# A change to a kernel

A Trainium2 kernel in raw Bass. Each change is traced through the code before it is run; then its result is given, and at the end why.

## The inputs

The reference program's inputs, by name, type and shape:

~~~text
x: float32 [4, 96, 64, 64]
L0_conv_ln_g: float32 [2, 96]
L0_conv_ln_b: float32 [2, 96]
L0_conv_in_w: float32 [2, 96, 384]
L0_conv_conv_w: float32 [2, 192, 4]
L0_conv_conv_b: float32 [2, 192]
L0_conv_xproj_w: float32 [2, 192, 38]
L0_conv_dt_w: float32 [2, 6, 192]
L0_conv_dt_b: float32 [2, 192]
L0_conv_A_log: float32 [2, 192, 16]
L0_conv_Dp: float32 [2, 192]
L0_conv_out_w: float32 [2, 192, 96]
L0_conv_gp_w: float32 [96, 96]
L0_conv_gp_b: float32 [96]
L0_conv_fus_w: float32 [96, 192]
L0_conv_fus_b: float32 [96]
L0_conv_bn_g: float32 [96]
L0_conv_bn_b: float32 [96]
L1_conv_in_w_a: float32 [192, 96]
L1_conv_conv_w_a: float32 [96, 1, 3, 3]
L1_conv_conv_b_a: float32 [96]
L1_conv_xproj_w_a: float32 [4, 22, 96]
L1_conv_dt_w_a: float32 [4, 96, 6]
L1_conv_dt_b_a: float32 [4, 96]
L1_conv_A_logs_a: float32 [384, 8]
L1_conv_Ds_a: float32 [384]
L1_conv_ln_g_a: float32 [96]
L1_conv_ln_b_a: float32 [96]
L1_conv_out_w_a: float32 [96, 96]
L1_conv_in_w_b: float32 [192, 96]
L1_conv_conv_w_b: float32 [96, 1, 3, 3]
L1_conv_conv_b_b: float32 [96]
L1_conv_xproj_w_b: float32 [4, 22, 96]
L1_conv_dt_w_b: float32 [4, 96, 6]
L1_conv_dt_b_b: float32 [4, 96]
L1_conv_A_logs_b: float32 [384, 8]
L1_conv_Ds_b: float32 [384]
L1_conv_ln_g_b: float32 [96]
L1_conv_ln_b_b: float32 [96]
L1_conv_out_w_b: float32 [96, 96]
L2_attn_w1: float32 [192, 96]
L2_attn_bn1_gamma: float32 [192]
L2_attn_bn1_beta: float32 [192]
L2_attn_bn1_mean: float32 [192]
L2_attn_bn1_var: float32 [192]
L2_attn_r: float32 [192, 192]
L2_attn_i: float32 [192, 192]
L2_attn_rb: float32 [192]
L2_attn_ib: float32 [192]
L2_attn_w2: float32 [96, 192]
L2_attn_bn2_gamma: float32 [96]
L2_attn_bn2_beta: float32 [96]
L2_attn_bn2_mean: float32 [96]
L2_attn_bn2_var: float32 [96]
L2_ffn_W1: float32 [384, 96]
L2_ffn_b1: float32 [384]
L2_ffn_W2: float32 [96, 384]
L2_ffn_b2: float32 [96]
L3_attn_Wqkv: float32 [96, 288]
L3_attn_bqkv: float32 [288]
L3_attn_Wff: float32 [96, 96]
L3_attn_bff: float32 [96]
L3_ffn_W1: float32 [384, 96]
L3_ffn_b1: float32 [384]
L3_ffn_W2: float32 [96, 384]
L3_ffn_b2: float32 [96]
~~~

## The kernel

This version passes the check below. Parts that the changes do not touch are left out, as marked.

~~~python
from contextlib import ExitStack
import numpy as np
import concourse.bass as bass
from concourse import mybir
F32 = mybir.dt.float32
BF16 = mybir.dt.bfloat16
F16 = mybir.dt.float16
F8 = mybir.dt.float8e5
ALU = mybir.AluOpType
ACT = mybir.ActivationFunctionType
C = 96
B = 4
HW = 64
L = HW * HW
T = 512
UNITS = B * L // T
EXP_LN = "natural_log_exp_and_others"
def wait(eng, semaphore, value):
    if isinstance(value, int) and value <= 0:
        return
    eng.wait_ge(semaphore, value)
class Phase:
    def __init__(self, nc, ctx, name):
        self.nc, self.ctx, self.name = nc, ctx, name
    def sb(self, name, shape, dt=F32):
        return self.ctx.enter_context(self.nc.sbuf_tensor(f"{self.name}_{name}", shape, dt))
    def ps(self, name, shape=(128, T), dt=F32):
# ... lines 28 to 34 stand in the diff
    HB = C // 32
    BLOCKS = 2 * HB
    G = BLOCKS * QUADS
    HG = G // 2
    RING_P = 16
    LAG = 2
    RING_H = 8
# ... lines 42 to 70 stand in the diff
        xres = p.sb("xres", [C, 2, T])
        xm = p.sb("xm", [C, T])
        sq = p.sb("sq", [C, T])
# ... lines 74 to 80 stand in the diff
        sp_ln = p.sb("sp_ln", [C, 2, T])
        sp_relu = p.sb("sp_relu", [C, 2, T])
        delta = p.sb("delta", [C, 2, T])
        du = p.sb("du", [C, 2, 2, T])
        delta_rep = p.sb("delta_rep", [128, 2, BLOCKS, T])
# ... lines 86 to 94 stand in the diff
        u_rep = [p.ps(f"u_rep{k}") for k in range(2)]
# ... lines 96 to 102 stand in the diff
        s_aexp, s_a = p.sem("aexp"), p.sem("a")
        s_xin = [p.sem("xin0"), p.sem("xin1")]
        s_xres = [p.sem("xres0"), p.sem("xres1")]
        s_mean, s_xm, s_sq, s_var = p.sem("mean"), p.sem("xm"), p.sem("sq"), p.sem("var")
        s_ln, s_rstd, s_xh, s_h, s_tail = p.sem("ln"), p.sem("rstd"), p.sem("xh"), p.sem("h"), p.sem("tail")
        s_before = p.sem("before")
        s_xz, s_raw, s_silu = p.sem("xz"), p.sem("raw"), p.sem("silu")
# ... lines 110 to 112 left out
        s_bc, s_bc_out, s_bc_rep = p.sem("bc"), p.sem("bc_out"), p.sem("bc_rep")
        s_du = p.sem("du")
        s_delta = [p.sem("delta0"), p.sem("delta1")]
        s_delta_out, s_rep_d, s_rep_u, s_dA = (
            [p.sem("delta_out0"), p.sem("delta_out1")], [p.sem("rep_d0"), p.sem("rep_d1")], p.sem("rep_u"), p.sem("dA"))
        s_dbx, s_scan, s_prod, s_carry, s_red = (p.sem("dbx"), p.sem("scan"), p.sem("prod"),
                                                 p.sem("carry"), p.sem("red"))
        s_diag = p.sem("diag")
# ... lines 121 to 151 stand in the diff
            def spread_bc(v, landed):
                sp.wait_ge(s_bc_out, landed)
                by_state = bc_rows[v].rearrange("(a n) t -> n a t", n=NB)
                for k in range(NB):
                    sp.dma_start(BC_rep[32 * k:32 * k + 32, v], by_state[k].unsqueeze(0).broadcast_to([32, 2 * QUADS, T])
                                 ).then_inc(s_bc_rep, 16)
            def store_delta(v, half, done):
                sp.wait_ge(s_delta[half], done)
                sp.dma_start(delta_rows[v, half], delta[:, half]).then_inc(s_delta_out[half], 16)
            def spread_delta(v, half, landed):
                sp.wait_ge(s_delta_out[half], landed)
                by_block = delta_rows[v, half].rearrange("(b c) t -> c b t", c=32)
                for k in range(NB):
                    sp.dma_start(delta_rep[32 * k:32 * k + 32, v, HB * half:HB * half + HB], by_block
                                 ).then_inc(s_rep_d[half], 16)
            def spread(v, done, landed):
                store_delta(v, 0, done)
                store_bc(v, done)
                spread_delta(v, 0, landed)
# ... lines 171 to 208 stand in the diff
            def mean(m, v):
                pe.wait_ge(s_xin[v], 16 * (m // 2 + 1) if isinstance(m, int) else 8 * (m - v) + 16)
                wait(pe, s_raw, 4 * m)
                nc.tensor.matmul(pre[0][0:C], centre_w[:], xin[:, v], start=True, stop=True).then_inc(s_mean, 1)
            def var(m, v):
# ... lines 214 to 257 stand in the diff
                    last = nc.tensor.matmul(y[32 * c:32 * c + 32], gather[:],
# ... lines 259 to 345 stand in the diff
            def silus(m, v):
                act.wait_ge(s_raw, 4 * m + 4)
# ... lines 348 to 359 stand in the diff
                nc.scalar.activation(sp_ln[:, half], sp_ln[:, half], ACT.Exp, scale=-1.0).then_inc(s_spe, 1)
                act.wait_ge(s_spe, 2 * m + half + 1)
                nc.scalar.activation(sp_ln[:, half], sp_ln[:, half], ACT.Ln, bias=1.0).then_inc(s_sp, 1)
# ... lines 363 to 367 left out
            def square(m):
# ... lines 369 to 371 left out
                nc.scalar.activation(xm[:], pre[0][0:C], ACT.Copy).then_inc(s_xm, 1)
                nc.scalar.activation(sq[:], pre[0][0:C], ACT.Square).then_inc(s_sq, 1)
            def evict_y(n, half):
                act.wait_ge(s_red, 2 * QUADS * n + QUADS * (half + 1))
                wait(act, s_out, n)
                nc.scalar.activation(ysk[:, half], y[:], ACT.Copy).then_inc(s_ysk, 1)
            def evict_out(n):
# ... lines 379 to 449 stand in the diff
                b, i = divmod(g, QUADS)
                dve.wait_ge(s_rep_u, BLOCKS * n + b + 1)
# ... lines 452 to 458 stand in the diff
                    elif has_next:
                        times_b(n + 1, 1 - u, 0)
                    dve.wait_ge(s_dA, G * n + s + 1)
# ... lines 462 to 468 stand in the diff
            times_b(0, 0, 0)
            bodies(dve, body)
        @block.gpsimd
        def _(pool):
            pool.wait_ge(s_set, 3)
# ... lines 474 to 478 left out
            def add_softplus(m, v, half):
                pool.wait_ge(s_sp, 2 * m + half + 1)
                wait(pool, s_delta_out[half], 16 * m)
                pool.tensor_tensor(delta[:, half], sp_relu[:, half], sp_ln[:, half], ALU.add).then_inc(s_delta[half], 1)
            def input_times_delta(m, v):
                pool.wait_ge(s_delta[0], m + 1)
                pool.wait_ge(s_delta[1], m + 1)
                wait(pool, s_rep_u, BLOCKS * (m - 1))
                pool.tensor_tensor(du[:, v], delta[:], xc[:, v], ALU.mult).then_inc(s_du, 1)
# ... lines 488 to 494 stand in the diff
                    wait(pool, s_red, 2 * QUADS * (n + (s - RING_P) // G) + QUADS * (before // HG) + before % QUADS + 1)
                    if s == 0:
# ... lines 497 to 503 stand in the diff
                    if has_ahead:
                        ahead_step(s, n + 2)
                    if has_next:
                        next_step(s, n + 1, 1 - u)
            def ahead_step(s, m):
                if s == 6:
                    normalise(m)
            def next_step(s, m, v):
                if s == 9:
                    add_softplus(m, v, 0)
                elif s == 11:
                    add_softplus(m, v, 1)
                elif s == 12:
                    input_times_delta(m, v)
            for s in range(G):
                ahead_step(s, 0)
            for s in range(G):
# ... lines 521 to 527 stand in the diff
    with nc.cleanup_on_exit(), ExitStack() as ctx:
        p = Phase(nc, ctx, name)
# ... lines 530 to 540 left out
        bias = p.sb("bias", [C, B])
# ... lines 542 to 544 left out
        scale = p.sb("scale", [C, 1])
# ... lines 546 to 560 left out
        s_w, s_x0, s_m, s_eps = p.sem("w"), [p.sem(f"x0{b}") for b in range(B)], [p.sem(f"m{b}") for b in range(B)], p.sem("eps")
        s_total, s_gp_ps, s_gp, s_b_ps, s_bias = (p.sem("total"), p.sem("gp_ps"), p.sem("gp"), p.sem("b_ps"),
                                                  p.sem("bias"))
        s_mm, s_ob, s_st, s_bn, s_ln, s_rs, s_scale, s_shift = (
            p.sem("mm"), p.sem("ob"), p.sem("st"), p.sem("bn"), p.sem("ln"), p.sem("rs"), p.sem("scale"),
# ... lines 566 to 569 left out
        s_norm, s_frame, s_out, s_zero = p.sem("norm"), p.sem("frame"), p.sem("out"), p.sem("zero")
# ... lines 571 to 680 left out
def ss2d_phase(nc, name, frames_io, x_out, proj_rows, weights, residual):
    N = 8
    D = 4
    NB = 4
    BLOCKS = C // 32
    G = 2 * BLOCKS
    GC = D * G
    R = 6
# ... lines 689 to 691 left out
    ROWS = T // HW
    P2 = HW + 2
    RING_H = 6
    RING_P = 12
    ACC = 5
    RING_A = 4
    with nc.cleanup_on_exit(), ExitStack() as ctx:
        p = Phase(nc, ctx, name)
        w_in, taps, cols, dt_b, ds_k, skip, w_proj, w_out, a_neg = (
            [p.sb(f"{what}{lay}", shape) for lay in range(2)]
            for what, shape in (("w_in", [C, 2 * C]), ("taps", [C, 9, C]), ("cols", [C, 3]), ("dt_b", [C, D]),
                                ("ds_k", [C, D]), ("skip", [C, 1]), ("w_proj", [C, D, C + 2 * N]),
                                ("w_out", [C, C]), ("a_neg", [128, GC])))
        sel = p.sb("sel", [C, BLOCKS, 128])
        gather = p.sb("gather", [128, 32])
        ident = p.sb("ident", [C, C])
# ... lines 708 to 712 left out
        xo = p.sb("xo", [C, ROWS, P2])
        xres = xo[:].rearrange("c y x -> c (y x)")[:, 0:T]
        xc = p.sb("xc", [C, 2 * L])
        Y = p.sb("Y", [C, 2 * L])
        sp_ln = p.sb("sp_ln", [C, T])
        dbc = p.sb("dbc", [C + 2 * N, 2, T])
        du = p.sb("du", [C, D, T])
        delta_rep = p.sb("delta_rep", [128, D, BLOCKS, T])
        BC_rep = p.sb("BC_rep", [128, D, 4, T])
        hs = p.sb("hs", [128, RING_H, T])
        x_dt, w_dt = ([hs[0:R, 2 * lay + v, 0:D * C].rearrange("r (k c) -> r k c", c=C) for lay in range(2)]
                      for v in range(2))
        prod = p.sb("prod", [128, RING_P, T])
        dA = p.sb("dA", [128, 4, T])
        zraw = p.sb("zraw", [C, T])
        carry = p.sb("carry", [128, (CH + 1) * GC])
# ... lines 729 to 733 left out
        pre = [p.ps(f"pre{k}") for k in range(2)]
        s_w1, s_wconv1 = p.sem("w1"), p.sem("wconv1")
        s_w, s_set, s_wconv, s_wd_ps, s_wd, s_aexp, s_a = (
            p.sem("w"), p.sem("set"), p.sem("wconv"), p.sem("wd_ps"), p.sem("wd"), p.sem("aexp"), p.sem("a"))
# ... lines 738 to 740 left out
        s_bc, s_out_rows, s_bc_rep = p.sem("bc"), p.sem("out_rows"), p.sem("bc_rep")
        s_relu, s_zr = p.sem("relu"), p.sem("zr")
        s_rep_d, s_rep_u, s_dA, s_dbx, s_scan, s_prod, s_carry, s_red = (
            p.sem("rep_d"), p.sem("rep_u"), p.sem("dA"), p.sem("dbx"), p.sem("scan"), p.sem("prod"),
            p.sem("carry"), p.sem("red"))
# ... lines 746 to 749 left out
        s_zin, s_z, s_sz, s_yg, s_xres, s_out, s_xo, s_store = (
            p.sem("zin"), p.sem("z"), p.sem("sz"), p.sem("yg"), p.sem("xres"), p.sem("out"), p.sem("xo"),
            p.sem("store"))
# ... lines 753 to 772 left out
        NW1 = 10
        s_diag = p.sem("diag")
        PRE = 3
# ... lines 776 to 800 left out
            def load_weights(lay, done, shared):
                w = weights[lay]
                for dst, src in ((w_in[lay], "in_w"), (taps[lay], "taps"), (cols[lay], "cols"), (dt_b[lay], "dt_b"),
                                 (ds_k[lay], "ds"), (x_dt[lay], "x_dt"), (w_dt[lay], "w_dt"), (w_out[lay], "w_out"),
                                 (a_neg[lay], "a_log")) + shared:
                    sp.dma_start(dst[:], w[src]).then_inc(done, 16)
                sp.dma_start(w_proj[lay][:, :, C:C + 2 * N], w["bc"]).then_inc(done, 16)
# ... lines 808 to 911 left out
            def delta_weights(lay):
                for k in range(D):
                    wait(pe, s_wd, D * lay + k)
                    nc.tensor.matmul(y[:, 0:C], x_dt[lay][:, k], w_dt[lay][:, k], start=True, stop=True
                                     ).then_inc(s_wd_ps, 1)
# ... lines 917 to 921 left out
            def convolve(lay, first, end, v=0, bank=pre[1]):
                for t in range(first, end):
                    dy, dx = divmod(t, 3)
                    last = nc.tensor.matmul(split(bank[0:C]), taps[lay][:, t], slabs[v][:, dy:dy + ROWS, dx:dx + HW],
                                            start=(t == 0), stop=(t == 8))
                if end == 9:
                    last.then_inc(s_conv, 1)
            def project(lay, k, image, r, all_rows):
                if k:
                    pe.wait_ge(s_xc, all_rows)
                nc.tensor.matmul(split(pre[0][0:C + 2 * N]), w_proj[lay][:, k], by_direction(xc, image, r, k),
                                 start=True, stop=True).then_inc(s_dd, 1)
# ... lines 934 to 941 left out
            def project_z(f, lay):
                pe.wait_ge(s_zin, 16 * (f + 1))
                nc.tensor.matmul(split(pre[1][0:C]), w_in[lay][:, C:2 * C], zin[:, :, 1:HW + 1], start=True, stop=True
                                 ).then_inc(s_z, 1)
            def project_out(f, lay):
                pe.wait_ge(s_yg, f + 1)
                if lay == 1:
                    pe.wait_ge(s_xres, 16 * (f - NA + 1))
                    nc.tensor.matmul(pre[1][0:C], ident[:], xres, start=True, stop=False)
                nc.tensor.matmul(pre[1][0:C], w_out[lay][:], xm[:], start=lay == 0, stop=True).then_inc(s_out, 1)
# ... lines 952 to 1088 left out
            def softplus_begin(lay, j, k):
                act.wait_ge(s_dd, j + 1)
                wait(act, s_delta, j)
                nc.scalar.activation(sp_ln[:], pre[0][0:C], ACT.Abs, bias=dt_b[lay][:, k:k + 1]).then_inc(s_spa, 1)
                wait(act, s_out_rows, 16 * (j - 1))
                wait(act, s_du, j - 1)
                nc.scalar.activation(dbc[0:C, k % 2], pre[0][0:C], ACT.Relu, bias=dt_b[lay][:, k:k + 1]).then_inc(s_relu, 1)
# ... lines 1096 to 1110 left out
            def evict_out(f, lay):
                act.wait_ge(s_out, f + 1)
                wait(act, s_store, 16 * f)
                if lay == 0:
                    nc.scalar.activation(xo[:, :, 1:HW + 1], split(pre[1][0:C]), ACT.Copy).then_inc(s_xo, 1)
                else:
                    nc.scalar.activation(xres, pre[1][0:C], ACT.Copy).then_inc(s_xo, 1)
# ... lines 1118 to 1122 left out
            def affine(f, lay):
                act.wait_ge(s_xh, f + 1)
                nc.scalar.activation(xm[:], xm[:], ACT.Identity, bias=cols[lay][:, 2:3], scale=cols[lay][:, 1:2]
                                     ).then_inc(s_yn, 1)
# ... lines 1127 to 1233 left out
            def conv_weights(lay, done):
                nc.vector.reduce_sum(skip[lay][:], ds_k[lay][:], axis=mybir.AxisListType.X)
                for t in range(9):
                    last = nc.vector.tensor_tensor(taps[lay][:, t], w_in[lay][:, 0:C], taps[lay][:, t], ALU.mult)
                last.then_inc(done, 1)
# ... lines 1239 to 1331 left out
            def gate(f):
                pool.wait_ge(s_yn, f + 1)
                pool.wait_ge(s_sz, f + 1)
                pool.tensor_tensor(xm[:], xm[:], zraw[:], ALU.mult).then_inc(s_yg, 1)
# ... lines 1336 to 1371 left out
RING = 4
def skewed(eng, parts):
    def at(t, u):
        for lag, step in parts:
            if not isinstance(t, int) or 0 <= t - lag < UNITS:
                step(t - lag, (u - lag) % RING)
# ... lines 1378 to 1386 left out
class TokenNorm:
    RING = 6
# ... lines 1389 to 1399 left out
        self.s_set = p.sem("lnset")
# ... lines 1401 to 1405 left out
    def later_loads(self, sp, source, first, end=B):
# ... lines 1407 to 1472 left out
def ffn_phase(nc, name, x_in, x_out, w):
    HID = 4 * C
# ... lines 1475 to 1486 left out
        w1 = p.sb("w1", [C, HID])
# ... lines 1488 to 1511 left out
        s_w, s_wq, s_bq, s_set = p.sem("w"), p.sem("wq"), p.sem("bq"), p.sem("set")
# ... lines 1513 to 1516 left out
        s_h8, s_out, s_o16, s_y16, s_res, s_store = (
            p.sem("h8set"), p.sem("out"), p.sem("o16"), p.sem("y16set"), p.sem("res"), p.sem("store"))
# ... lines 1519 to 1652 left out
        s_w, s_ones, s_zero, s_bff = p.sem("w"), p.sem("ones"), p.sem("zero"), p.sem("bff")
# ... lines 1654 to 1656 left out
        s_o, s_res, s_store = p.sem("o"), p.sem("res"), p.sem("store")
# ... lines 1658 to 1777 left out
        self.first = [p.ps(f"first{k}") for k in range(2)]
        self.second = [p.ps(f"second{k}") for k in range(2)]
        self.s_first, self.s_mid = p.sem("first"), p.sem("mid")
        self.s_second, self.s_res = p.sem("second"), p.sem("res")
        self.s_store = [p.sem(f"store{k}") for k in range(2)]
# ... lines 1783 to 1837 left out
        w1 = p.sb("w1", [C + 1, HID2])
# ... lines 1839 to 1844 left out
        scale = p.sb("scale", [C + 1, HID2])
# ... lines 1846 to 1851 left out
        s_w, s_eps, s_ones = p.sem("w"), p.sem("epsset"), p.sem("ones")
# ... lines 1853 to 1926 left out
def fourier_mid_phase(nc, name, spectrum, scratch, w):
    RING = 3
# ... lines 1929 to 1934 left out
        src = p.sb("src", [128, RING, NC8, HID2])
# ... lines 1936 to 1938 left out
        first = [p.ps(f"first{k}") for k in range(4)]
        z_ps = [p.ps(f"z{k}") for k in range(2)]
        second = [p.ps(f"second{k}") for k in range(2)]
        s_w = p.sem("w")
        s_in = [p.sem(f"in{k}") for k in range(RING)]
        s_first, s_mid, s_zps, s_z, s_second, s_res = (p.sem("first"), p.sem("mid"), p.sem("zps"), p.sem("z"),
                                                       p.sem("second"), p.sem("res"))
        s_store = [p.sem(f"store{k}") for k in range(2)]
# ... lines 1947 to 1984 left out
            def project(c, a):
                n = 2 * c + a
                pe.wait_ge(s_mid, PAIRS * c + 2 * a + 2)
                wait(pe, s_z, n - 1)
                for i in range(4):
                    for h in range(2):
                        last = nc.tensor.matmul(z_ps[a][:, i * C:(i + 1) * C], mid[:, c % 2, 2 * a + i // 2, i % 2, h],
                                                w2[:, h], start=(h == 0), stop=(h == 1))
                last.then_inc(s_zps, 1)
# ... lines 1994 to 2039 left out
def fourier_out_phase(nc, name, x_in, x_out, spectrum, w):
    RING = 4
    with nc.cleanup_on_exit(), ExitStack() as ctx:
# ... lines 2043 to 2045 left out
        src = p.sb("src", [128, RING, NC8, C])
# ... lines 2047 to 2050 left out
        scale = p.sb("scale", [C, 1])
# ... lines 2052 to 2055 left out
        s_w, s_eps, s_ln, s_rs, s_scale, s_drop, s_shift = (
# ... lines 2057 to 2060 left out
        s_y_ps, s_o, s_res, s_out = p.sem("yps"), p.sem("oset"), p.sem("res"), p.sem("out")
        block = ctx.enter_context(nc.Block())
        @block.sync
        def _(sp):
            def load(c):
# ... lines 2066 to 2087 left out
        def _(pe):
            pe.wait_ge(s_w, 32)
            for c in range(CHUNKS):
                pe.wait_ge(s_in[c % RING], 16 * (c // RING + 1))
                wait(pe, s_o, c - 3)
                for i in range(NC8):
                    last = nc.tensor.matmul(y_ps[c % 4][0:C, i * HW:(i + 1) * HW], src[:, c % RING, i],
# ... lines 2095 to 2128 left out
def conv_attn_hybrid(nc, x_units, x_images, out, w):
    def scratch(name, *shape):
        return nc.dram_tensor(name, shape, F32, kind="Internal").ap()
    seq = [scratch(f"seq{i}", C, UNITS, T) for i in range(2)]
# ... lines 2133 to 2135 left out
    bc_units = scratch("bc_units", 2, 32, T)
    delta_units = scratch("delta_units", 2, 2, C, T)
# ... lines 2138 to 2145 stand in the diff
    fourier_mid_phase(nc, "fmid", by_n2, by_k1, w["fourier"])
    fourier_out_phase(nc, "fout", lambda b: tokens[0][:, b], lambda b: tokens[1][:, b], by_k1, w["fourier"])
# ... lines 2148 to 2150 left out
def _blocks():
    sel = np.zeros((C, C // 32, 128), np.float32)
    gather = np.zeros((128, 32), np.float32)
# ... lines 2154 to 2158 left out
def _layout(inputs):
# ... lines 2160 to 2162 left out
    for i in range(2):
        q = {k[len("L0_conv_"):]: v[i] for k, v in inputs.items() if k.startswith("L0_conv_") and v.shape[0] == 2}
        xp = q["xproj_w"]
        sel, gather = _blocks()
# ... lines 2167 to 2179 left out
    for s in "ab":
        q = {k[len("L1_conv_"):-2]: v for k, v in inputs.items() if k.startswith("L1_conv_") and k.endswith("_" + s)}
        xp = q["xproj_w"]
        sel, gather = _blocks()
# ... lines 2184 to 2215 left out
def kernel(**inputs):
# ... lines 2217 to 2226 left out
    x_units, x_images = dram("x_units", units), dram("x_images", images)
    weights = {phase: {k: dram(f"in_{phase}_{k}", a) for k, a in w.items()} for phase, w in phases.items()}
# ... lines 2229 to 2232 left out
~~~

## The check

Each version is built for the chip and then run in the instruction-level simulator with its race detector on. The run must end, and the outputs must be finite and agree with the reference within bounds. A version can fail by a data race, a semaphore race, a deadlock, NaN or inf, wrong values, a read of memory that it has not written, or a refusal by the build. The simulator fills memory that was never written with NaN and refuses most reads of bytes that still belong to an earlier tile.

## Change 1, to the kernel above

~~~diff
--- before.py
+++ after.py
@@ -28,7 +28,7 @@
         return self.ctx.enter_context(self.nc.psum_tensor(f"{self.name}_{name}", list(shape), dt))
     def sem(self, name):
         return self.nc.alloc_semaphore(f"{self.name}_{name}")
-def mamba_phase(nc, name, x_in, x_out, bc_rows, delta_rows, w):
+def mamba_phase(nc, name, x_layers, bc_rows, delta_rows, weights):
     N = 16
     NB = 4
     QUADS = N // NB
@@ -42,29 +42,20 @@
     RING_A = 6
     R = 6
     K = 4
+    NU = 2 * UNITS
+    SLOTS = 2 * B
     with nc.cleanup_on_exit(), ExitStack() as ctx:
         p = Phase(nc, ctx, name)
-        w_in = p.sb("w_in", [C, 4 * C])
-        taps = p.sb("taps", [C, K, 2 * C])
-        w_conv = p.sb("w_conv", [C, K, 2 * C])
-        conv_b = p.sb("conv_b", [C, 2])
-        dt_b = p.sb("dt_b", [C, 2])
-        skip = p.sb("skip", [C, 2])
-        ln_g = p.sb("ln_g", [C, 1])
-        ln_b = p.sb("ln_b", [C, 1])
-        w_bc = p.sb("w_bc", [C, 2, 2 * N])
-        x_dt = p.sb("x_dt", [R, 2 * C])
-        w_dt = p.sb("w_dt", [R, 2 * C])
-        w_proj = p.sb("w_proj", [C, 2, 2 * C + 2 * N])
-        w_out = p.sb("w_out", [C, 2, C])
-        a_log = p.sb("a_log", [128, G])
-        a_exp = p.sb("a_exp", [128, G])
-        a_neg = p.sb("a_neg", [128, G])
+        w_in, w_conv, conv_b, dt_b, skip, ln_g, ln_b, w_proj, w_out, a_neg, skip_w = (
+            [p.sb(f"{what}{lay}", shape) for lay in range(2)]
+            for what, shape in (("w_in", [C, 4 * C]), ("w_conv", [C, K, 2 * C]), ("conv_b", [C, 2]), ("dt_b", [C, 2]),
+                                ("skip", [C, 2]), ("ln_g", [C, 1]), ("ln_b", [C, 1]),
+                                ("w_proj", [C, 2, 2 * C + 2 * N]), ("w_out", [C, 2, C]), ("a_neg", [128, G]),
+                                ("skip_w", [C, 2, C])))
         sel = p.sb("sel", [C, HB, 128])
         gather = p.sb("gather", [128, 32])
         ident = p.sb("ident", [C, C])
         centre_w = p.sb("centre_w", [C, C])
-        skip_w = p.sb("skip_w", [C, 2, C])
         mean_w = p.sb("mean_w", [C, C])
         eps = p.sb("eps", [C, 1])
         xin = p.sb("xin", [C, 2, T])
@@ -74,7 +65,7 @@
         rstd = p.sb("rstd", [C, T])
         xh = p.sb("xh", [C, T])
         h = p.sb("h", [C, K - 1 + T])
-        tails = p.sb("tails", [C, UNITS + B, K - 1])
+        tails = p.sb("tails", [C, 2 * (UNITS + B), K - 1])
         raw = p.sb("raw", [C, 4, T])
         xz = p.sb("xz", [C, 2, 4, T])
         xc, sz = xz[:, :, 0:2], xz[:, :, 2:4]
@@ -86,9 +77,10 @@
         bc = p.sb("bc", [2 * N, T])
         BC_rep = p.sb("BC_rep", [128, 2, 2 * QUADS, T])
         hs = p.sb("hs", [128, RING_H, T])
+        x_dt, w_dt = ([hs[0:R, 2 * lay + v, 0:2 * C] for lay in range(2)] for v in range(2))
         prod = p.sb("prod", [128, RING_P, T])
         dA = p.sb("dA", [128, RING_A, T])
-        carry = p.sb("carry", [128, (UNITS + B) * G])
+        carry = p.sb("carry", [128, (SLOTS + 1) * G])
         ysk = p.sb("ysk", [C, 2, T])
         xo = p.sb("xo", [C, T])
         out_ps = p.ps("out_ps", (C, T))
@@ -96,7 +88,7 @@
         dbx = [p.ps(f"dbx{k}") for k in range(2)]
         y = p.ps("y", (C, T))
         pre = [p.ps(f"pre{k}") for k in range(2)]
-        s_w = p.sem("w")
+        s_w, s_w1, s_wconv1 = p.sem("w"), p.sem("w1"), p.sem("wconv1")
         s_set = p.sem("set")
         s_wconv = p.sem("wconv")
         s_wd_ps, s_wd = p.sem("wd_ps"), p.sem("wd")
@@ -121,31 +113,36 @@
         s_ysk, s_yg, s_out, s_xo, s_store = (p.sem("ysk"), p.sem("yg"), p.sem("out"), p.sem("xo"),
                                              p.sem("store"))
         NW = 15
+        NW1 = 12
         def dbx_bank(g):
             b, i = divmod(g, QUADS)
             return (u_rep if i == QUADS - 1 else dbx)[(b if i == QUADS - 1 else b + i) % 2]
         def bodies(eng, body):
-            body(0, 0, True, True)
-            body(1, 1, True, True)
-            with eng.Fori(1, UNITS // 2 - 2) as i:
-                body(2 * i, 0, True, True)
-                body(2 * i + 1, 1, True, True)
-            for n in range(UNITS - 4, UNITS):
-                body(n, n % 2, n + 1 < UNITS, n + 2 < UNITS)
+            def at(n):
+                body(n, n % 2, [m // UNITS if 0 <= m < NU else None for m in (n - 1, n, n + 1, n + 2, n + 3)])
+            for n in range(2):
+                at(n)
+            for first, end, lay in ((2, UNITS - 4, 0), (UNITS + 2, NU - 4, 1)):
+                with eng.Fori(first // 2, end // 2) as i:
+                    body(2 * i, 0, [lay] * 5)
+                    body(2 * i + 1, 1, [lay] * 5)
+                for n in range(end, min(end + 6, NU)):
+                    at(n)
         block = ctx.enter_context(nc.Block())
         @block.sync
         def _(sp):
-            for dst, src in (
-                (w_in[:], w["in_w"]), (taps[:], w["taps"]),
-            ):
-                sp.dma_start(dst, src).then_inc(s_w, 16)
-            for dst, src in ((conv_b, "conv_b"), (dt_b, "dt_b"), (skip, "skip"), (ln_g, "ln_g"), (ln_b, "ln_b"),
-                             (x_dt, "x_dt"), (w_dt, "w_dt"), (w_out, "w_out"), (a_log, "a_log"),
-                             (sel, "sel"), (gather, "gather"), (ident, "ident"),
-                             (w_bc, "bc")):
-                sp.dma_start(dst[:], w[src]).then_inc(s_w, 16)
-            sp.dma_start(xin[:, 0], x_in[:, 0]).then_inc(s_xin[0], 16)
-            sp.dma_start(xin[:, 1], x_in[:, 1]).then_inc(s_xin[1], 16)
+            def load_weights(lay, done, shared):
+                w = weights[lay]
+                for dst, src in ((w_in[lay], "in_w"), (w_conv[lay], "taps"), (conv_b[lay], "conv_b"), (dt_b[lay], "dt_b"),
+                                 (skip[lay], "skip"), (ln_g[lay], "ln_g"), (ln_b[lay], "ln_b"), (x_dt[lay], "x_dt"),
+                                 (w_dt[lay], "w_dt"), (w_out[lay], "w_out"), (a_neg[lay], "a_log")) + shared:
+                    sp.dma_start(dst[:], w[src]).then_inc(done, 16)
+                sp.dma_start(w_proj[lay][:, :, 2 * C:2 * C + 2 * N], w["bc"]).then_inc(done, 16)
+            load_weights(0, s_w, ((sel, "sel"), (gather, "gather"), (ident, "ident")))
+            x_first = x_layers[0]
+            sp.dma_start(xin[:, 0], x_first[:, 0]).then_inc(s_xin[0], 16)
+            sp.dma_start(xin[:, 1], x_first[:, 1]).then_inc(s_xin[1], 16)
+            load_weights(1, s_w1, ())
             def store_bc(v, done):
                 sp.wait_ge(s_bc, done)
                 sp.dma_start(bc_rows[v], bc[:]).then_inc(s_bc_out, 16)
@@ -171,38 +168,43 @@
                 spread_bc(v, landed)
                 store_delta(v, 1, done)
                 spread_delta(v, 1, landed)
-            def body(n, u, has_next, has_ahead):
-                load, last, read, done, landed = (sp.snap(v) for v in (n + 3, n - 1, n + 2, n + 2, 16 * n + 32))
-                now = sp.snap(n)
-                if not (isinstance(n, int) and n + 3 >= UNITS):
+            def body(n, u, lays):
+                prev, lay, nxt, _, after = lays
+                read, done, landed, now = (sp.snap(v) for v in (n + 2, n + 2, 16 * n + 32, n))
+                own, = (sp.snap(v) for v in (n - UNITS * lay,))
+                if after is not None:
+                    load = sp.snap(n + 3 - UNITS * after)
                     wait(sp, s_mean, read)
-                    sp.dma_start(xin[:, 1 - u], x_in[:, bass.ds(load, 1)].rearrange("c a t -> c (a t)")
+                    sp.dma_start(xin[:, 1 - u], x_layers[after][:, bass.ds(load, 1)].rearrange("c a t -> c (a t)")
                                  ).then_inc(s_xin[1 - u], 16)
-                wait(sp, s_out, last)
-                sp.dma_start(xres[:, u], x_in[:, bass.ds(now, 1)].rearrange("c a t -> c (a t)")
+                if prev is not None:
+                    sp.wait_ge(s_out, now)
+                sp.dma_start(xres[:, u], x_layers[lay][:, bass.ds(own, 1)].rearrange("c a t -> c (a t)")
                              ).then_inc(s_xres[u], 16)
-                if not (isinstance(n, int) and n == 0):
+                if prev is not None:
+                    last = sp.snap(n - 1 - UNITS * prev)
                     wait(sp, s_xo, now)
-                    sp.dma_start(x_out[:, bass.ds(last, 1)].rearrange("c a t -> c (a t)"), xo[:]
+                    sp.dma_start(x_layers[prev + 1][:, bass.ds(last, 1)].rearrange("c a t -> c (a t)"), xo[:]
                                  ).then_inc(s_store, 16)
-                if has_next:
+                if nxt is not None:
                     spread(1 - u, done, landed)
             sp.wait_ge(s_mean, 1)
-            sp.dma_start(xin[:, 0], x_in[:, 2]).then_inc(s_xin[0], 16)
+            sp.dma_start(xin[:, 0], x_first[:, 2]).then_inc(s_xin[0], 16)
             spread(0, 1, 16)
             bodies(sp, body)
-            sp.wait_ge(s_xo, UNITS)
-            sp.dma_start(x_out[:, UNITS - 1], xo[:]).then_inc(s_store, 16)
-            sp.wait_ge(s_store, 16 * UNITS)
+            sp.wait_ge(s_xo, NU)
+            sp.dma_start(x_layers[2][:, UNITS - 1], xo[:]).then_inc(s_store, 16)
+            sp.wait_ge(s_store, 16 * NU)
         @block.tensor
         def _(pe):
             pe.wait_ge(s_w, 16 * NW)
-            for half in range(2):
-                if half:
-                    pe.wait_ge(s_wd, 1)
-                nc.tensor.matmul(y[:, 0:2 * C], x_dt[:, half * C:half * C + C], w_dt[:],
-                                 start=True, stop=True).then_inc(s_wd_ps, 1)
-            pe.wait_ge(s_set, 4)
+            def delta_weights(lay):
+                for half in range(2):
+                    wait(pe, s_wd, 2 * lay + half)
+                    nc.tensor.matmul(y[:, 0:2 * C], x_dt[lay][:, half * C:half * C + C], w_dt[lay],
+                                     start=True, stop=True).then_inc(s_wd_ps, 1)
+            delta_weights(0)
+            pe.wait_ge(s_set, 3)
             pe.wait_ge(s_diag, 3)
             pe.wait_ge(s_wconv, 1)
             pe.wait_ge(s_wd, 2)
@@ -214,44 +216,44 @@
                 pe.wait_ge(s_sq, m + 1)
                 pe.wait_ge(s_xm, m + 1)
                 nc.tensor.matmul(pre[0][0:C], mean_w[:], sq[:], start=True, stop=True).then_inc(s_var, 1)
-            def convolve(m, j, k):
+            def convolve(lay, m, j, k):
                 if k == 0:
                     pe.wait_ge(s_h, m + 1)
                     pe.wait_ge(s_before, m + 1)
                     wait(pe, (s_relu, s_bc)[j], (2 * m - 1, m)[j])
-                mm = nc.tensor.matmul(pre[1 - j][0:C], w_conv[:, k, j * C:j * C + C], h[:, k:k + T],
+                mm = nc.tensor.matmul(pre[1 - j][0:C], w_conv[lay][:, k, j * C:j * C + C], h[:, k:k + T],
                                       start=(k == 0), stop=(k == K - 1))
                 if k == K - 1:
                     mm.then_inc(s_xz, 1)
-            def project_z(m, j):
+            def project_z(lay, m, j):
                 pe.wait_ge(s_raw, 4 * m + j + 1)
-                nc.tensor.matmul(pre[1 - j][0:C], w_in[:, (2 + j) * C:(3 + j) * C], h[:, K - 1:K - 1 + T],
+                nc.tensor.matmul(pre[1 - j][0:C], w_in[lay][:, (2 + j) * C:(3 + j) * C], h[:, K - 1:K - 1 + T],
                                  start=True, stop=True).then_inc(s_xz, 1)
-            def project(m, v, half, has_ahead=False):
+            def project(lay, m, v, half, has_ahead=False):
                 pe.wait_ge(s_silu, m + 1)
                 if half and has_ahead:
                     pe.wait_ge(s_ln, m + 2)
                 at, wide = (C, C + 2 * N) if half else (0, C)
                 for kh in range(2):
-                    last = nc.tensor.matmul(pre[1 - half][0:wide], w_proj[:, kh, at:at + wide],
+                    last = nc.tensor.matmul(pre[1 - half][0:wide], w_proj[lay][:, kh, at:at + wide],
                                             xc[:, v, kh], start=(kh == 0), stop=(kh == 1))
                 last.then_inc(s_dd, 1)
-            def project_out(n, u, kh):
+            def project_out(lay, n, u, kh):
                 if kh == 0:
                     wait(pe, s_xo, n)
                     pe.wait_ge(s_xres[u], 16 * (n // 2 + 1) if isinstance(n, int) else 8 * (n - u) + 16)
                     nc.tensor.matmul(out_ps[:], ident[:], xres[:, u], start=True, stop=False)
                 pe.wait_ge(s_yg, 2 * n + kh + 1)
-                mm = nc.tensor.matmul(out_ps[:], w_out[:, kh], ysk[:, kh], start=False, stop=(kh == 1))
+                mm = nc.tensor.matmul(out_ps[:], w_out[lay][:, kh], ysk[:, kh], start=False, stop=(kh == 1))
                 if kh == 1:
                     mm.then_inc(s_out, 1)
             def rep_input(v, b):
                 nc.tensor.matmul(u_rep[b % 2][:], sel[:, b % HB], du[:, v, b // HB], start=True, stop=True
                                  ).then_inc(s_rep_u, 1)
-            def sum_quad(n, u, half, i):
+            def sum_quad(lay, n, u, half, i):
                 if i == 0:
                     wait(pe, s_ysk, 2 * n + half)
-                    nc.tensor.matmul(y[:], skip_w[:, half], xc[:, u, half], start=True, stop=False)
+                    nc.tensor.matmul(y[:], skip_w[lay][:, half], xc[:, u, half], start=True, stop=False)
                 g = HG * half + QUADS * (HB - 1) + i
                 pe.wait_ge(s_prod, G * n + g + 1)
                 for c in range(HB):
@@ -259,87 +261,97 @@
                                             prod[:, (G * u + HG * half + QUADS * c + i) % RING_P],
                                             start=False, stop=(i == QUADS - 1))
                 last.then_inc(s_red, 1)
-            def next_step(s, m, v, has_ahead):
+            def next_step(s, lay, m, v, has_ahead):
                 if s == 7:
-                    project(m, v, 0)
-                    project(m, v, 1, has_ahead)
-            def ahead_step(s, m, v):
+                    project(lay, m, v, 0)
+                    project(lay, m, v, 1, has_ahead)
+            def ahead_step(s, lay, m, v):
                 if s == 2:
                     mean(m, v)
                 elif s == 5:
                     var(m, v)
                 elif 14 <= s < 22:
-                    convolve(m, (s - 14) // K, (s - 14) % K)
+                    convolve(lay, m, (s - 14) // K, (s - 14) % K)
                 elif s >= 22:
-                    project_z(m, s - 22)
-            def body(n, u, has_next, has_ahead):
+                    project_z(lay, m, s - 22)
+            def body(n, u, lays):
+                prev, lay, nxt, ahead, _ = lays
+                has_next, has_ahead = nxt is not None, ahead is not None
                 for s in range(G):
                     b = s // QUADS
                     if has_next:
-                        next_step(s, n + 1, 1 - u, has_ahead)
+                        next_step(s, nxt, n + 1, 1 - u, has_ahead)
                     if s % QUADS == QUADS - 1 and (b + 2 < BLOCKS or has_next):
                         if b + 2 == BLOCKS:
                             pe.wait_ge(s_du, n + 2)
                         pe.wait_ge(s_scan, G * n + s + 1)
                         rep_input(u if b + 2 < BLOCKS else 1 - u, (b + 2) % BLOCKS)
                     if has_ahead:
-                        ahead_step(s, n + 2, u)
-                    if s == 6 and not (isinstance(n, int) and n == 0):
-                        project_out(n - 1, 1 - u, 0)
-                        project_out(n - 1, 1 - u, 1)
+                        ahead_step(s, ahead, n + 2, u)
+                    if s == 6 and prev is not None:
+                        project_out(prev, n - 1, 1 - u, 0)
+                        project_out(prev, n - 1, 1 - u, 1)
                     at = s - LAG - QUADS * (HB - 1)
                     if at >= 0 and at % HG < QUADS:
-                        sum_quad(n, u, at // HG, at % HG)
-                    elif at + G - HG < QUADS and not (isinstance(n, int) and n == 0):
-                        sum_quad(n - 1, 1 - u, 1, at + G - HG)
+                        sum_quad(lay, n, u, at // HG, at % HG)
+                    elif at + G - HG < QUADS and prev is not None:
+                        sum_quad(prev, n - 1, 1 - u, 1, at + G - HG)
             for s in range(G):
-                ahead_step(s, 0, 0)
+                ahead_step(s, 0, 0, 0)
             for s in range(G):
-                ahead_step(s, 1, 1)
-                next_step(s, 0, 0, True)
+                ahead_step(s, 0, 1, 1)
+                next_step(s, 0, 0, 0, True)
+            pe.wait_ge(s_w1, 16 * NW1)
+            delta_weights(1)
+            pe.wait_ge(s_wconv1, 1)
+            pe.wait_ge(s_wd, 4)
+            pe.wait_ge(s_diag, 5)
             pe.wait_ge(s_du, 1)
             for b in range(2):
                 rep_input(0, b)
             bodies(pe, body)
             for i in range(QUADS - LAG, QUADS):
-                sum_quad(UNITS - 1, 1, 1, i)
-            project_out(UNITS - 1, 1, 0)
-            project_out(UNITS - 1, 1, 1)
+                sum_quad(1, NU - 1, 1, 1, i)
+            project_out(1, NU - 1, 1, 0)
+            project_out(1, NU - 1, 1, 1)
         @block.scalar
         def _(act):
             act.wait_ge(s_w, 16 * NW)
             nc.scalar.preload_act_table_set(EXP_LN)
-            nc.scalar.activation(a_exp[:], a_log[:], ACT.Exp).then_inc(s_aexp, 1)
-            act.wait_ge(s_aexp, 1)
-            nc.scalar.mul(a_neg[:], a_exp[:], -1.0).then_inc(s_a, 1)
-            for half in range(2):
-                act.wait_ge(s_wd_ps, half + 1)
-                nc.scalar.activation(w_proj[:, half, 0:2 * C], y[:, 0:2 * C], ACT.Copy).then_inc(s_wd, 1)
+            def layer_weights(lay):
+                nc.scalar.activation(a_neg[lay][:], a_neg[lay][:], ACT.Exp).then_inc(s_aexp, 1)
+                act.wait_ge(s_aexp, lay + 1)
+                nc.scalar.mul(a_neg[lay][:], a_neg[lay][:], -1.0).then_inc(s_a, 1)
+                for half in range(2):
+                    nc.scalar.activation(skip_w[lay][:, half], ident[:], ACT.Copy, scale=skip[lay][:, half:half + 1]
+                                         ).then_inc(s_diag, 1)
+                for half in range(2):
+                    act.wait_ge(s_wd_ps, 2 * lay + half + 1)
+                    nc.scalar.activation(w_proj[lay][:, half, 0:2 * C], y[:, 0:2 * C], ACT.Copy).then_inc(s_wd, 1)
+                act.wait_ge(s_a, lay + 1)
+            layer_weights(0)
             act.wait_ge(s_set, 3)
-            act.wait_ge(s_a, 1)
-            for half in range(2):
-                nc.scalar.activation(skip_w[:, half], ident[:], ACT.Copy, scale=skip[:, half:half + 1]).then_inc(s_diag, 1)
             def rsqrt(m):
                 act.wait_ge(s_var, m + 1)
                 wait(act, s_xh, m)
                 nc.scalar.activation(rstd[:], pre[0][0:C], ACT.Ln, bias=eps[:]).then_inc(s_ln, 1)
                 act.wait_ge(s_ln, m + 1)
                 nc.scalar.activation(rstd[:], rstd[:], ACT.Exp, scale=-0.5).then_inc(s_rstd, 1)
-            def affine(m):
+            def affine(lay, m):
                 wait(act, s_xz, 4 * m)
                 wait(act, s_tail, m - B + 1)
-                nc.scalar.activation(h[:, 0:K - 1], tails[:, bass.ds(m, 1)].rearrange("c a k -> c (a k)"), ACT.Copy
+                nc.scalar.activation(h[:, 0:K - 1], tails[:, bass.ds(m + B * lay, 1)].rearrange("c a k -> c (a k)"), ACT.Copy
                                      ).then_inc(s_before, 1)
                 act.wait_ge(s_xh, m + 1)
-                nc.scalar.activation(h[:, K - 1:K - 1 + T], xh[:], ACT.Identity, bias=ln_b[:], scale=ln_g[:]
+                nc.scalar.activation(h[:, K - 1:K - 1 + T], xh[:], ACT.Identity, bias=ln_b[lay][:], scale=ln_g[lay][:]
                                      ).then_inc(s_h, 1)
-                nc.scalar.activation(tails[:, bass.ds(m + B, 1)].rearrange("c a k -> c (a k)"), xh[:, T - K + 1:T],
-                                     ACT.Identity, bias=ln_b[:], scale=ln_g[:]).then_inc(s_tail, 1)
-            def to_raw(m, j):
+                nc.scalar.activation(tails[:, bass.ds(m + B * lay + B, 1)].rearrange("c a k -> c (a k)"), xh[:, T - K + 1:T],
+                                     ACT.Identity, bias=ln_b[lay][:], scale=ln_g[lay][:]).then_inc(s_tail, 1)
+            def to_raw(lay, m, j):
                 act.wait_ge(s_xz, 4 * m + j + 1)
                 wait(act, s_silu, m)
                 if j < 2:
-                    nc.scalar.activation(raw[:, j], pre[1 - j][0:C], ACT.Identity, bias=conv_b[:, j:j + 1]
+                    nc.scalar.activation(raw[:, j], pre[1 - j][0:C], ACT.Identity, bias=conv_b[lay][:, j:j + 1]
                                          ).then_inc(s_raw, 1)
                 else:
                     nc.scalar.activation(raw[:, j], pre[3 - j][0:C], ACT.Copy).then_inc(s_raw, 1)
@@ -348,12 +360,12 @@
                 wait(act, s_yg, 2 * (m - 1))
                 nc.scalar.activation(xz[:, v], raw[:], ACT.Silu).then_inc(s_silu, 1)
                 nc.scalar.preload_act_table_set(EXP_LN)
-            def softplus_begin(m, half):
+            def softplus_begin(lay, m, half):
                 act.wait_ge(s_dd, 2 * m + half + 1)
                 wait(act, s_delta[half], m)
-                nc.scalar.activation(sp_ln[:, half], pre[1 - half][0:C], ACT.Abs, bias=dt_b[:, half:half + 1]
+                nc.scalar.activation(sp_ln[:, half], pre[1 - half][0:C], ACT.Abs, bias=dt_b[lay][:, half:half + 1]
                                      ).then_inc(s_spa, 1)
-                nc.scalar.activation(sp_relu[:, half], pre[1 - half][0:C], ACT.Relu, bias=dt_b[:, half:half + 1]
+                nc.scalar.activation(sp_relu[:, half], pre[1 - half][0:C], ACT.Relu, bias=dt_b[lay][:, half:half + 1]
                                      ).then_inc(s_relu, 1)
             def softplus_end(m, half):
                 act.wait_ge(s_spa, 2 * m + half + 1)
@@ -379,71 +391,84 @@
                 act.wait_ge(s_out, n + 1)
                 wait(act, s_store, 16 * n)
                 nc.scalar.activation(xo[:], out_ps[:], ACT.Copy).then_inc(s_xo, 1)
-            def next_step(s, m, v):
+            def next_step(s, lay, m, v):
                 if 2 <= s < 5 and not (s == 2 and isinstance(m, int) and m == 1):
-                    to_raw(m, s - 1)
+                    to_raw(lay, m, s - 1)
                 elif s == 10:
                     silus(m, v)
                 elif s == 13:
-                    softplus_begin(m, 0)
+                    softplus_begin(lay, m, 0)
                     softplus_end(m, 0)
                 elif s == 14:
-                    softplus_begin(m, 1)
+                    softplus_begin(lay, m, 1)
                     copy_bc(m)
                 elif s == 15:
                     softplus_end(m, 1)
-            def ahead_step(s, m):
+            def ahead_step(s, lay, m):
                 if s == 7:
                     square(m)
                 elif s == 9:
                     rsqrt(m)
                 elif s == 16:
-                    affine(m)
+                    affine(lay, m)
                 elif s == 22:
-                    to_raw(m, 0)
-            def body(n, u, has_next, has_ahead):
+                    to_raw(lay, m, 0)
+            def body(n, u, lays):
+                prev, lay, nxt, ahead, _ = lays
+                has_next, has_ahead = nxt is not None, ahead is not None
+                split = UNITS - B
+                last_of_layer = isinstance(n, int) and split <= n < UNITS
+                to, = (act.snap(v) for v in (SLOTS * G if last_of_layer else (n + B) % SLOTS * G,))
+                if prev is not None:
+                    last = isinstance(n, int) and split <= n - 1 < UNITS
+                    to_before, = (act.snap(v) for v in (SLOTS * G if last else (n - 1 + B) % SLOTS * G,))
                 for s in range(G):
                     if s in (0, HG):
                         act.wait_ge(s_rep_d[s // HG], 64 * n + 64)
                     wait(act, s_scan, G * n + s - RING_A + 1)
-                    nc.scalar.activation(dA[:, s % RING_A], delta_rep[:, u, s // QUADS], ACT.Exp, scale=a_neg[:, s:s + 1]
+                    nc.scalar.activation(dA[:, s % RING_A], delta_rep[:, u, s // QUADS], ACT.Exp, scale=a_neg[lay][:, s:s + 1]
                                          ).then_inc(s_dA, 1)
-                    if s >= RING_A or not (isinstance(n, int) and n == 0):
-                        at = G * (n + B) + s - RING_A
+                    if s >= RING_A or prev is not None:
+                        at = to + s - RING_A if s >= RING_A else to_before + G + s - RING_A
                         nc.scalar.activation(carry[:, bass.ds(at, 1)], hs[:, (s - RING_A) % RING_H, T - 1:T], ACT.Copy
                                              ).then_inc(s_carry, 1)
                     if has_ahead:
-                        ahead_step(s, n + 2)
+                        ahead_step(s, ahead, n + 2)
                     if has_next:
-                        next_step(s, n + 1, 1 - u)
-                    if s == 6 and not (isinstance(n, int) and n == 0):
+                        next_step(s, nxt, n + 1, 1 - u)
+                    if s == 6 and prev is not None:
                         evict_y(n - 1, 1)
                     if s == 19:
                         evict_y(n, 0)
-                    if s == 12 and not (isinstance(n, int) and n == 0):
+                    if s == 12 and prev is not None:
                         evict_out(n - 1)
             for s in range(G):
-                ahead_step(s, 0)
+                ahead_step(s, 0, 0)
             for s in range(G):
-                ahead_step(s, 1)
-                next_step(s, 0, 0)
-            to_raw(1, 1)
+                ahead_step(s, 0, 1)
+                next_step(s, 0, 0, 0)
+            to_raw(0, 1, 1)
+            act.wait_ge(s_w1, 16 * NW1)
+            layer_weights(1)
             bodies(act, body)
-            evict_y(UNITS - 1, 1)
-            evict_out(UNITS - 1)
+            evict_y(NU - 1, 1)
+            evict_out(NU - 1)
         @block.vector
         def _(dve):
             nc.vector.memset(mean_w[:], 1.0 / C).then_inc(s_set, 1)
             nc.vector.memset(eps[:], 1e-5).then_inc(s_set, 1)
-            nc.vector.memset(carry[:, 0:B * G], 0.0)
-            nc.vector.memset(tails[:, 0:B], 0.0).then_inc(s_set, 1)
+            nc.vector.memset(carry[:], 0.0)
+            nc.vector.memset(tails[:], 0.0).then_inc(s_set, 1)
             dve.wait_ge(s_set, 3)
             dve.wait_ge(s_w, 16 * NW)
-            nc.vector.tensor_copy(w_proj[:, :, 2 * C:2 * C + 2 * N], w_bc[:]).then_inc(s_set, 1)
             nc.vector.tensor_tensor(centre_w[:], ident[:], mean_w[:], ALU.subtract).then_inc(s_diag, 1)
-            for k in range(K):
-                last = nc.vector.tensor_tensor(w_conv[:, k], w_in[:, 0:2 * C], taps[:, k], ALU.mult)
-            last.then_inc(s_wconv, 1)
+            def conv_weights(lay, done):
+                for k in range(K):
+                    last = nc.vector.tensor_tensor(w_conv[lay][:, k], w_in[lay][:, 0:2 * C], w_conv[lay][:, k], ALU.mult)
+                last.then_inc(done, 1)
+            conv_weights(0, s_wconv)
+            dve.wait_ge(s_w1, 16 * NW1)
+            conv_weights(1, s_wconv1)
             def times_b(n, v, g):
                 if g == 0:
                     dve.wait_ge(s_bc_rep, 64 * n + 64)
@@ -452,7 +477,11 @@
                 if i < QUADS - 1:
                     wait(dve, s_scan, G * n + g - (2, 2, 1)[i])
                 nc.vector.tensor_tensor(dbx_bank(g)[:], u_rep[b % 2][:], BC_rep[:, v, i], ALU.mult).then_inc(s_dbx, 1)
-            def body(n, u, has_next, has_ahead):
+            def body(n, u, lays):
+                has_next = lays[2] is not None
+                at_first, = (dve.snap(v) for v in (n % SLOTS * G,))
+                if isinstance(n, int) and n == UNITS - B:
+                    nc.vector.memset(carry[:, UNITS % SLOTS * G:(UNITS % SLOTS + B) * G], 0.0)
                 for s in range(G):
                     if s + 1 < G:
                         times_b(n, u, s + 1)
@@ -462,7 +491,7 @@
                     dve.wait_ge(s_dbx, G * n + s + 1)
                     wait(dve, s_prod, G * n + s - RING_H + 1)
                     wait(dve, s_carry, G * n + s - RING_H + 1)
-                    at = G * n + s
+                    at = at_first + s
                     nc.vector.tensor_tensor_scan(hs[:, s % RING_H], dA[:, s % RING_A],
                                                  dbx_bank(s)[:], carry[:, bass.ds(at, 1)], op0=ALU.mult, op1=ALU.add
                                                  ).then_inc(s_scan, 1)
@@ -488,7 +517,9 @@
             def gate(n, u, half):
                 pool.wait_ge(s_ysk, 2 * n + half + 1)
                 pool.tensor_tensor(ysk[:, half], ysk[:, half], sz[:, u, half], ALU.mult).then_inc(s_yg, 1)
-            def body(n, u, has_next, has_ahead):
+            def body(n, u, lays):
+                prev, _, nxt, ahead, _ = lays
+                has_next, has_ahead = nxt is not None, ahead is not None
                 for s in range(G):
                     pool.wait_ge(s_scan, G * n + s + 1)
                     before = (s - RING_P) % G
@@ -497,7 +528,7 @@
                         pool.wait_ge(s_bc_rep, 64 * n + 64)
                     pool.tensor_tensor(prod[:, (G * u + s) % RING_P], hs[:, s % RING_H], BC_rep[:, u, QUADS + s % QUADS],
                                        ALU.mult).then_inc(s_prod, 1)
-                    if s == 3 and not (isinstance(n, int) and n == 0):
+                    if s == 3 and prev is not None:
                         gate(n - 1, 1 - u, 1)
                     if s == 18:
                         gate(n, u, 0)
@@ -521,7 +552,7 @@
                 ahead_step(s, 1)
                 next_step(s, 0, 0)
             bodies(pool, body)
-            gate(UNITS - 1, 1, 1)
+            gate(NU - 1, 1, 1)
 def fusion_phase(nc, name, x_orig, mamba, x_res, x_norm, w):
     CH = L // T
     P2 = HW + 2
@@ -2138,8 +2169,7 @@
     tokens = [scratch(f"tokens{i}", C, B, L) for i in range(4)]
     by_n2 = scratch("by_n2", B, 2 * HW, HW, HID2)
     by_k1 = scratch("by_k1", B, 2 * HW, HW, C)
-    mamba_phase(nc, "mamba0", x_units, seq[0], bc_units, delta_units, w["mamba0"])
-    mamba_phase(nc, "mamba1", seq[0], seq[1], bc_units, delta_units, w["mamba1"])
+    mamba_phase(nc, "mamba", (x_units, *seq), bc_units, delta_units, (w["mamba0"], w["mamba1"]))
     fusion_phase(nc, "fusion", x_images, seq[1], hybrid, frames_io[:, 0:B], w["fusion"])
     ss2d_phase(nc, "scan", frames_io, tokens[0], proj_rows, (w["scan_a"], w["scan_b"]), hybrid)
     fourier_in_phase(nc, "fin", lambda b: tokens[0][:, b], by_n2, w["fourier"])
~~~

### Trace

1. Hunks in order.
- Signature: `x_layers`, `weights` for two layers.
- `NU = 64`, `SLOTS = 8`; weight tiles per layer; `taps`, `w_bc`, `a_log`, `a_exp` go.
- `tails` doubles to 72 slots.
- `x_dt`, `w_dt` become views of `hs[0:R, 2*lay+v]`; `carry` becomes 9*G = 216 columns.
- New `s_w1`, `s_wconv1`, `NW1 = 12`; `bodies` runs 64 units with `lays`.
- SP: `load_weights`; loads and stores through `x_layers`; `xres` now waits `s_out >= now`.
- PE: `delta_weights(lay)`; `s_set` wait 4 to 3; layer 1 setup after the prologue.
- ACT: `layer_weights` (in-place `a_neg`), `tails` index, `to`/`to_before` ring into `carry`.
- DVE: whole memsets, in-place `conv_weights`, `at_first`, a new `carry` memset at n = 28.
- Pool: `prev` tests only. The caller makes one call.

2. Counts. UNITS = 32, QUADS = 4, HB = 3, BLOCKS = 6, G = 24. Layer 0 issues 11 + 3 + 1 = 15 DMAs, equal to NW. Layer 1 issues 12, equal to NW1. `s_set` has three printed increments, and PE, ACT, DVE and Pool wait for 3. `s_diag` reaches 3 after `centre_w` and two `skip_w[0]`, then 5. Its fourth increment lies behind ACT's prologue, which needs PE past `s_diag >= 3`, so the value 3 has one meaning.

3. Loop cover. Static 0, 1; loop i = 1..13 gives 2..27; static 28..33; loop i = 17..29 gives 34..59; static 60..63. At n = 27, n+3 = 30 is layer 0; at n = 34, n-1 = 33 is layer 1; at n = 59, n+3 = 62 < 64. `[lay] * 5` is right in both loops.

4. Does layer 1 setup deadlock? PE `delta_weights(1)` waits `s_wd >= 2`, then 3. ACT reaches `layer_weights(1)` after `to_raw(0, 1, 1)`, which needs `s_xz >= 6` from PE's prologue, already issued. DVE `conv_weights(1)` needs only `s_w1`. PE then waits `s_wd >= 4`, so `y` is drained before the first `sum_quad`. No cycle.

5. Are the `hs` aliases overwritten early? Slots 0..3, partitions 0..5, start partition 0, are read by `delta_weights`. The first scan into `hs[:, 0]` waits `s_dbx`, which follows `s_rep_u >= 1`. `rep_input(0, 0)` comes after `pe.wait_ge(s_wd, 4)`, which follows all four `s_wd_ps` completions. That chain orders the reads before the scan.

6. In-place `a_neg`. Exp, `act.wait_ge(s_aexp, lay + 1)`, mul, `act.wait_ge(s_a, lay + 1)`: ordered. In `w_proj`, the DMA fills columns 192..223 and ACT fills 0..191, which are disjoint; PE reads after `s_w`/`s_w1` and `s_wd`.

7. DRAM between layers. Body 29 loads unit 0 of `seq[0]` (`after = 1`, load = 0), stored in body 1. `evict_out(m)` waits `s_store >= 16*m`, and SP waited `s_xo >= 28` in body 28, so stores 0..26 have landed. Body n loads unit n-29 and knows stores up to n-3. The `xres` loads (own = n-32) are covered likewise.

8. `tails`. Layer 0 reads 0..31 and writes 4..35. Layer 1, m = 32..63, reads 36..67 and writes 40..71. Slots 36..39 are only memset, so layer 1 starts from zeros; 71 < 72. Reader m needs writer m-4, and `wait(act, s_tail, m - B + 1)` gives that.

9. `carry` ring values. Unit n reads slot n % 8 and its result goes to slot (n+4) % 8. Units 28..31 write to dump slot 8 (columns 192..215), and `to_before` follows at n = 29..32. Units 32..35 read slots 0..3, columns 0..95, which the memset at n = 28 clears: `UNITS % SLOTS * G` = 0 to 96. The top index is 192 + 24 + 5 - 6 = 215, in range. The indexing is consistent.

10. Ring reuse. Unit n's write to slot (n+4) % 8 overwrites what scan n-4 read. The copy follows `wait(act, s_scan, G*n + s - RING_A + 1)`, which covers all scans of n-4. The read by unit n+4 follows `wait(dve, s_carry, G*n + s - RING_H + 1)`, far beyond the count of unit n's copies.

11. The new memset against ACT. Slots 0..3 were last written for units 20..23. Unit 23's last six columns are copied in ACT body 24, `s_carry` counts up to 24*24 = 576. DVE in body 27 waited `s_carry >= 648 + 23 - 7 = 664`. Later ACT writes to slot 0 come from unit 36. Both sides are ordered by those waits.

12. The new memset against DVE's own scans. Is the last read of slot 3 finished before the memset writes it? Unit 27 reads slot 27 % 8 = 3, columns 72..95; its last scan, s = 23, reads `carry[:, 95]`. Body 28 begins with `nc.vector.memset(carry[:, 0:96], 0.0)`. It carries no wait and no increment.
- The waits DVE has passed by then: at s = 23 of body 27, `times_b(28, 0, 0)` waits `s_scan >= 672 + 0 - 2 = 670`, so scans with index up to 669, that is s = 21.
- `s_prod` and `s_carry` reach back RING_H = 8 scans. `s_dA >= 672` implies ACT saw `s_scan >= 648 + 23 - 5 = 666`. `s_rep_u >= 169` is the increment PE issued in body 27 at s = 19, after `s_scan >= 668`.
- Scans s = 22 and s = 23, reading columns 94 and 95, are therefore not known complete when the memset issues directly behind them.
- Lines 462 to 468 are printed: the scan is the last instruction of the step, and no wait follows it.

13. Does queue order close it? The Trainium skill, "PSUM — Partial Sum Buffer", calls the VectorE queue strict FIFO, which is issue order. The Trainium skill, "VectorE: DVE Perf Modes", says the drain between two DVE ops is a start-to-start gap and no visibility fence, and that an instruction not held starts before earlier ones finish. The memset writes SBUF from quadrant 0, as the scan's output does, so it is not held. On a same-engine write after read in particular, the Trainium skill does not say. The code itself guards the same pattern by semaphore: `wait(dve, s_scan, G * n + g - (2, 2, 1)[i])` protects a `dbx` bank read by an earlier scan on this engine. The memset has no such line, so columns 94 and 95 have a read and a write with no semaphore between them.

14. The later read of the zeros. Unit 32 reads column 0 four bodies later. The memset increments nothing, so its completion is implied through later DVE instructions, such as the scans counted on `s_scan`; this is a weaker point than step 12.

15. Space. The second layer adds roughly 1.5 + 3 + 1.75 + 0.75 + 0.75 KiB. Removed are `taps` (3 KiB), `x_dt`/`w_dt` (1.5 KiB) and 2.5 KiB of `carry`. Net growth is small. PSUM is unchanged. The `%` on a loop register goes through `snap`; its lowering is not printed.

16. Weighing. Counts, aliases, DRAM hand-over and ring indices close on printed waits. The open item is the memset at n = 28 over `carry[:, 94:96]`, issued behind scans 670 and 671 without a wait on `s_scan >= 672`. It occurs on every schedule, at the end of layer 0. The forecast is a data race there, with doubt over whether same-engine order alone is accepted for a write after a read.

Verdict before the run: it fails with a data race (chance of passing: 36 in 100).

### Result

The version failed with a data race.

~~~text
RaceCondition: Single-core race (core 0)
WRITE(mamba_carry) without proper synchronization with prior op READ(mamba_carry) which is DVE instruction #1356, but this WRITE is only synchronized with DVE instructions through #1355.
Prior Instruction I-6620 : DVE TensorScalarPtr out=[dt.float32@mamba_hs_set+3072:[[4096, 128], [1, 512]]] in=[dt.float32@mamba_dA_set+2048:[[3072, 128], [1, 512]], dt.float32@mamba_carry_set:R[DVE_tmp_6625][[216, 128], [1, 1]], dt.float32@mamba_dbx1_set:[[512, 128], [1, 512]]] op0=AluOpType.mult reverse0=False op1=AluOpType.add reverse1=False apply_transpose=False is_tensor_scalar_addr=False is_scalar_tensor_tensor=True is_tensor_tensor_scan=True negate_second_output=False  update:S[mamba_scan]++1
Current Instruction I-6660 : DVE Memset out=[dt.float32@mamba_carry_set:[[216, 128], [1, 96]]] mode=Const constant=0 
~~~

## Trying a fix

Step 12 found it. The message's WRITE is the n = 28 memset of 96 columns. Its prior READ, DVE instruction #1356, takes one column through a register; by step 12 that is scan 671 reading column 95. The repair is to supply a completion wait for that scan before the memset.

~~~diff
--- before.py
+++ after.py
@@ -482,4 +482,5 @@
                 at_first, = (dve.snap(v) for v in (n % SLOTS * G,))
                 if isinstance(n, int) and n == UNITS - B:
+                    dve.wait_ge(s_scan, G * n)
                     nc.vector.memset(carry[:, UNITS % SLOTS * G:(UNITS % SLOTS + B) * G], 0.0)
                 for s in range(G):
~~~

At n = 28 the wait asks for s_scan >= 672, which all scans 0..671 reach; they are queued earlier and need nothing behind the wait, so no deadlock arises. Units 32..35 read the zeros long after scans behind the memset have been waited for. No count or space changes. The remaining risk is a second fault at the layer hand-over, in bodies 29 to 35 or the second loop, hidden by the first stop. Chance of passing: 87 in 100.

The patched version passed the check.

The run confirms that `dve.wait_ge(s_scan, G * n)` suffices for the check; the patched version was not run on a chip. The wait cures the fault, covering scans 670 and 671, and gives up starting the memset behind them. The cause's "by step 12 that is scan 671 reading column 95" is false: `hs` slot 6, `dA` slot 4 and `dbx1` fit s = 22, scan 670, column 94. No further printed place needs mending.

## Why change 1 failed

The last scan of unit 27 was open as well as the named one. Counting 14 DVE instructions before body 0 and 48 per body puts the s = 22 scan at 14 + 27·48 + 46, the number in the message. The instruction just before it is `times_b` for g = 23, known complete through `s_dbx >= 672`; the highest `s_scan` wait passed is 670, which covers scans up to 669.

The rule comes from the message: a DVE write such as this memset, which itself reads none of the bytes, needs a wait or an explicit drain after an earlier DVE instruction's read of the same bytes. Before the change each unit had its own `carry` columns, and the only memset of `carry` stood before `dve.wait_ge(s_set, 3)`.

Harm on a chip is not shown here: the Trainium skill, "VectorE: DVE Perf Modes", measures stale data for a same-engine read after write, which is the other direction.

The trace in hindsight. Step 12 decided it: its counts 670, 666 and 668 hold, and the message names s = 22, one of the two scans it left uncovered. It omitted the `s_dbx >= 672` wait, which sets the message's boundary but does not reach that scan. Step 1 is wrong in one detail: besides the `prev` tests, Pool's closing `gate` moves from `UNITS - 1` to `NU - 1`. The result settles the doubt of steps 13 and 16 for the checker: queue order is not accepted. The weaker point of step 14 is no fault for the checker, since the patched version passes with a memset that increments nothing; later scans carry its order. Steps 2 and 4 rested partly on left-out Pool and ACT lines, and step 15 left the lowering of `%` open, which the passing run settles for the build.

To carry over. When a change reuses slots of a buffer and adds a write to them, such as a mid-stream memset, work out which instructions the waits passed by then prove complete, directly or through another engine's waits, and compare them with the last readers and writers of those columns, even when these run on the same engine.
